# A change to a kernel

A Trainium2 kernel in Tile for eight cores. Each change is traced through the code before it is run; then its result is given, and at the end why.

## The inputs

From the reference program:

~~~python
kernel_name = 'mk_seq_postln_d2_jaxref_r8_34c032'
~~~

The reference program's inputs, by name, type and shape, before any split over the cores:

~~~text
L0_attn_hidden_states: bfloat16 [2, 512, 512]
L0_attn_Wq: bfloat16 [4096, 512]
L0_attn_bq: bfloat16 [4096]
L0_attn_Wk: bfloat16 [1024, 512]
L0_attn_bk: bfloat16 [1024]
L0_attn_Wv: bfloat16 [1024, 512]
L0_attn_bv: bfloat16 [1024]
L0_attn_Wo: bfloat16 [512, 4096]
L0_attn_M: bfloat16 [8, 128, 128]
L0_attn_z: bfloat16 [8, 128]
L0_ffn_w_gate: bfloat16 [1376, 512]
L0_ffn_w_up: bfloat16 [1376, 512]
L0_ffn_w_down: bfloat16 [512, 1376]
L1_attn_Wqkv: bfloat16 [512, 384]
L1_attn_bqkv: bfloat16 [384]
L1_attn_Wo: bfloat16 [128, 512]
L1_attn_bo: bfloat16 [512]
L1_ffn_w_gate: bfloat16 [1376, 512]
L1_ffn_w_up: bfloat16 [1376, 512]
L1_ffn_w_down: bfloat16 [512, 1376]
~~~

## The kernel

This version passes the check below.

~~~python
import concourse.bass as bass
from concourse import mybir
from concourse.masks import make_identity
A = mybir.AluOpType
AF = mybir.ActivationFunctionType
BF = mybir.dt.bfloat16
F32 = mybir.dt.float32
I8 = mybir.dt.int8
ALL = ("core_a", "core_b", "hbm")
ROWS = (96, 76)
WIDE = (768, 640)
TRUNC = 0.5 - 2.0**-16
EPS_HI = 137.0 * 2.0**-27
EPS_LO = 1e-6 - EPS_HI
def input_shard_spec():
    return {
        "L0_attn_hidden_states": ("core_a", ("core_b", "hbm"), None),
        "L0_attn_Wq": (ALL, None),
        "L0_attn_bq": (ALL,),
        "L0_attn_Wo": (None, ALL),
        "L0_attn_M": (ALL, None, None),
        "L0_attn_z": (ALL, None),
        "L0_ffn_w_gate": (ALL, None),
        "L0_ffn_w_up": (ALL, None),
        "L0_ffn_w_down": (ALL, None),
        "L1_ffn_w_gate": (ALL, None),
        "L1_ffn_w_up": (ALL, None),
        "L1_ffn_w_down": (ALL, None),
    }
def kernel(tc, ins, outs):
    nc = tc.nc
    V, S, G, T, SP = nc.vector, nc.scalar, nc.gpsimd, nc.tensor, nc.sync
    out = outs[0]
    with tc.sbuf_pool(name="sb", bufs=1) as sb, tc.psum_pool(
        name="tp", bufs=2
    ) as tpp, tc.psum_pool(name="acc", bufs=5) as accp, tc.psum_pool(
        name="wm", bufs=1
    ) as warmpool:
        def tile(shape, dt, name):
            return sb.tile(shape, dt, name=name)
        class Gathered:
            def __init__(self, name, dst, dst_ap, src_ap, **kw):
                self.dst = dst
                self.sem = tc.alloc_semaphore(name)
                G.remote_dma_broadcast_einops(dst_ap, src_ap, remote_sem=self.sem, **kw)
            def wait(self, eng, sixteen):
                eng.wait_ge(self.sem, sixteen, synchronizes=[eng.lower_ap(self.dst[:])])
        def acc(name):
            return accp.tile([128, 512], F32, name=name, tag="acc")
        def tp():
            return tpp.tile([128, 1024], BF, name="tpt", tag="tp")
        def vcopy(o, i):
            V.tensor_copy(o, i)
        def scopy(o, i):
            S.activation(o, i, AF.Copy)
        xo = tile([128, 512], BF, "xo")
        wq = tile([128, 512], BF, "wq")
        wo = tile([128, 4, 512], BF, "wo")
        m_sb = tile([128, 128], BF, "m_sb")
        z_sb = tile([128, 1], BF, "z_sb")
        bq_sb = tile([128, 128], BF, "bq_sb")
        wn = {}
        for layer in (0, 1):
            for i in range(2):
                wn[layer, i] = tile([ROWS[i], 2, 512], BF, f"w{layer}gu{i}")
            wn[layer, "down"] = tile([64, 1376], BF, f"w{layer}down")
        wqkv = tile([128, 4, 384], BF, "wqkv")
        wo1 = tile([128, 512], BF, "wo1")
        bqk = tile([128, 3], BF, "bqk")
        bo = tile([1, 512], BF, "bo")
        zeros = tile([128, 512], BF, "zeros")
        ones = tile([128, 512], BF, "ones")
        V.memset(zeros[:], 0.0)
        G.memset(bq_sb[:], 0.0)
        G.memset(bq_sb[32:33, :], 1.0)
        G.memset(ones[:], 1.0)
        xr = ins["L0_attn_hidden_states"][:, :, :].flatten_outer_dims()
        SP.dma_start(out=xo[:, 0:256], in_=xr[:, 0:256])
        S.dma_start(out=xo[:, 256:512], in_=xr[:, 256:512])
        SP.dma_start(out=wo[:], in_=ins["L0_attn_Wo"][:, :].rearrange("(t p) c -> p t c", p=128))
        S.dma_start(out=wq[:], in_=ins["L0_attn_Wq"][0:128, :])
        SP.dma_start(out=bq_sb[0:1, :], in_=ins["L0_attn_bq"][0:128].unsqueeze(0))
        SP.dma_start(out=z_sb[:], in_=ins["L0_attn_z"][:, :].rearrange("o d -> d o"))
        SP.dma_start(out=m_sb[:], in_=ins["L0_attn_M"][0])
        def load_gu(layer, i):
            r0 = (0, 96)[i]
            for a, nm in enumerate(("gate", "up")):
                SP.dma_start(out=wn[layer, i][:, a, :], in_=ins[f"L{layer}_ffn_w_{nm}"][r0 : r0 + ROWS[i], :])
        def load_down(layer):
            wd = ins[f"L{layer}_ffn_w_down"][:, :].rearrange("p (r j) -> p r j", r=8)
            SP.dma_start(out=wn[layer, "down"][:, 0:768].rearrange("p (r j) -> p r j", r=8), in_=wd[:, :, 0:96])
            SP.dma_start(out=wn[layer, "down"][:, 768:1376].rearrange("p (r j) -> p r j", r=8), in_=wd[:, :, 96:172])
        def hold(*ts):
            for t in ts:
                V.memset(t[0:1, 0:1] if len(t.shape) == 2 else t[0:1, 0, 0:1], 0.0)
        WO = [tile([128, 8, 256], BF, f"WO{h}") for h in range(2)]
        WGU = {}
        WD = {}
        for layer in (0, 1):
            for i in range(2):
                WGU[layer, i] = tile([128, 8, WIDE[i]], BF, f"W{layer}gu{i}")
            WD[layer] = [tile([128, 8, 6, 64], BF, f"W{layer}downA"), tile([128, 8, 5, 64], BF, f"W{layer}downB")]
        KT = tile([128, 8, 128], BF, "KT")
        VW = [tile([128, 8, 256], BF, f"VW{h}") for h in range(2)]
        RT = tile([128, 8, 128], BF, "RT")
        OUT = [tile([128, 8, 256], BF, f"OUT{h}") for h in range(2)]
        wjunk = tile([128, 16], BF, "wjunk")
        WJ = tile([128, 8, 16], BF, "WJ")
        t16 = T.to_reg(16)
        sp16 = SP.to_reg(16)
        G.memset(wjunk[:], 0.0)
        ident = tile([128, 128], BF, "ident")
        make_identity(nc, ident[:])
        eps = tile([128, 1], F32, "eps")
        epsv = tile([128, 1], BF, "epsv")
        G.memset(epsv[:], 0.0)
        G.memset(epsv[0:1, :], EPS_HI)
        G.memset(epsv[32:33, :], EPS_LO)
        minus1 = tile([128, 1], F32, "minus1")
        V.memset(minus1[:], -1.0)
        dum = tile([128, 1], F32, "dum")
        V.memset(eps[:], 1e-5)
        V.memset(dum[:], 0.0)
        with tc.manual_schedule():
            def table(f):
                S.activation(dum[:], dum[:], f)
            def warm(n, w=512):
                for _ in range(n):
                    T.matmul(warmp[:, 0:w], zeros[:, 0:128], zeros[:, 0:w], start=True, stop=True)
            warmp = warmpool.tile([128, 512], F32, name="warmp")
            table(AF.Exp)
            for layer in (0, 1):
                G.memset(WGU[layer, 1][:, :, 608:640], 0.0)
            gWJ = Gathered("warm", WJ, WJ[:], wjunk[:], repeat="R p f -> S p R f")
            warm(6)
            def transpose4(src, dst, evac):
                p = tp()
                for k in range(4):
                    T.transpose(p[:, k * 128 : (k + 1) * 128], src[:, k * 128 : (k + 1) * 128], ident[:])
                evac(dst, p[:, 0:512])
            def transpose_x(xb, xT, fill=0, after=None):
                for h in range(2):
                    if h:
                        warm(fill, 256)
                    p = tp()
                    for k in (2 * h, 2 * h + 1):
                        T.transpose(p[:, k * 128 : (k + 1) * 128], xb[:, k * 128 : (k + 1) * 128], ident[:])
                    if after:
                        after(h)
                    V.tensor_copy(xT[:, h * 256 : h * 256 + 256], p[:, h * 256 : h * 256 + 256])
            def prep_gu(layer, i, evac):
                src, n = wn[layer, i], ROWS[i]
                p = tp()
                for a in range(2):
                    for k in range(4):
                        T.transpose(p[:, (a * 4 + k) * n : (a * 4 + k + 1) * n], src[:, a, k * 128 : (k + 1) * 128], ident[0:n, 0:n])
                st = tile([128, 8 * n], BF, f"s{layer}gu{i}")
                evac(st[:], p[:, 0 : 8 * n])
                dst = WGU[layer, i][:, :, 0 : 8 * n].rearrange("p k (r j) -> p k r j", r=8)
                src = st[:].rearrange("p (k j) -> p k j", k=8)
                def send(lo, hi):
                    return Gathered(f"gu{layer}{i}{lo}", WGU[layer, i], dst[:, :, :, lo:hi], src[:, :, lo:hi],
                                    repeat="R p k j -> S p k R j")
                return send
            def prep_d(layer, evac):
                src = wn[layer, "down"]
                p = accp.tile([128, 1024], BF, name="dtp", tag="acc")
                for c in range(11):
                    n = 128 if c < 10 else 96
                    T.transpose(p[0:n, c * 64 : (c + 1) * 64], src[:, c * 128 : c * 128 + n], ident[0:64, 0:64])
                sa = tile([128, 384], BF, f"s{layer}da")
                sb_ = tile([128, 320], BF, f"s{layer}db")
                G.memset(sb_[64:128, 256:320], 0.0)
                evac(sa[:], p[:, 0:384])
                evac(sb_[:, 0:256], p[:, 384:640])
                evac(sb_[0:96, 256:320], p[0:96, 640:704])
                return [lambda i=i, w=w, s=s: Gathered(f"d{layer}{i}", w, w[:].rearrange("p r c j -> p r (c j)"), s[:],
                                                       repeat="R p f -> S p R f")
                        for i, (w, s) in enumerate(zip(WD[layer], (sa, sb_)))]
            wqT = tile([128, 512], BF, "wqT")
            XT = [tile([128, 8, 2, 128], BF, f"XT{h}") for h in range(2)]
            xTo = [tile([128, 256], BF, f"xTo{h}") for h in range(2)]
            gX = []
            for h in range(2):
                p = tp()
                for k in range(2):
                    T.transpose(p[:, k * 128 : (k + 1) * 128], xo[:, h * 256 + k * 128 : h * 256 + (k + 1) * 128], ident[:])
                vcopy(xTo[h][:], p[:, 0:256])
                gX.append(Gathered(f"x{h}", XT[h], XT[h][:].rearrange("p r k t -> p r (k t)"), xTo[h][:],
                                   repeat="R p f -> S p R f"))
            hold(wn[0, 0], wn[0, 1], wn[0, "down"])
            load_gu(0, 0)
            load_gu(0, 1)
            load_down(0)
            pq, e, sig, pn, pden, den, ret, woT = ({} for _ in range(8))
            def q_part(j, h):
                if h == 0:
                    pq[j] = acc("pq")[:, 0:256]
                    T.matmul(pq[j], bq_sb[:], ones[:, 0:256], start=True, stop=False)
                    return
                for k in range(2):
                    T.matmul(pq[j], wqT[:, (2 * h - 2 + k) * 128 : (2 * h - 1 + k) * 128], XT[h - 1][:, 2 * j : 2 * j + 2, k, :],
                             start=False, stop=(h == 2 and k == 1))
            def exp_part(j):
                e[j] = tile([128, 256], F32, f"e{j}")
                S.activation(e[j][:], pq[j], AF.Exp, bias=minus1[:])
            def sig_part(j):
                sig[j] = tile([128, 256], BF, f"sig{j}")
                V.scalar_tensor_tensor(sig[j][:], e[j][:], 1.0, pq[j], A.min, A.max)
            def eps_part(j):
                pn[j] = acc("pn")
                pden[j] = tpp.tile([128, 2], F32, name="pden", tag="tp")
                T.matmul(pden[j][:, 0:1], ones[:, 0:128], epsv[:], start=True, stop=False)
            def num_part(j):
                for c in range(2):
                    if c:
                        T.matmul(pden[j][:, 1:2], ones[:, 0:128], epsv[:], start=True, stop=False)
                    T.matmul(pden[j][:, c : c + 1], sig[j][:, c * 128 : (c + 1) * 128], z_sb[:], start=False, stop=True)
                for c in range(2):
                    T.matmul(pn[j][:, c * 128 : (c + 1) * 128], sig[j][:, c * 128 : (c + 1) * 128], m_sb[:],
                             start=True, stop=True)
            def den_part(j):
                den[j] = tile([128, 2], F32, f"den{j}")
                V.reciprocal(den[j][:], pden[j][:, 0:2])
            def scale_part(j, eng):
                ret[j] = tile([128, 2, 128], BF, f"ret{j}")
                if eng is S:
                    for c in range(2):
                        S.activation(ret[j][:, c, :], pn[j][:, c * 128 : (c + 1) * 128], AF.Copy, scale=den[j][:, c : c + 1])
                else:
                    V.tensor_tensor(ret[j][:], pn[j][:, 0:256].rearrange("p (h e) -> p h e", h=2),
                                    den[j][:].unsqueeze(2).broadcast_to((128, 2, 128)), A.mult)
            def ret_transpose(j, evac):
                p = accp.tile([128, 1024], BF, name="rtp", tag="acc")
                for c in range(2):
                    T.transpose(p[:, c * 128 : (c + 1) * 128], ret[j][:, c, :], ident[:])
                evac(retT[:, j * 256 : (j + 1) * 256], p[:, 0:256])
            def prep_wo(h):
                p = tpp.tile([128, 256], F32, name="pwo", tag="tp")
                for t in range(2):
                    for g in range(4):
                        T.matmul(p[:, t * 128 : (t + 1) * 128], wo[:, 2 * h + t, g * 128 : (g + 1) * 128], ident[:],
                                 start=(g == 0), stop=(g == 3))
                woT[h] = tile([128, 256], BF, f"woT{h}")
                (scopy, vcopy)[h](woT[h][:], p[:])
            def send_wo(h):
                return Gathered(f"wo{h}", WO[h], WO[h][:], woT[h][:], repeat="R p f -> S p R f")
            retT = tile([128, 1024], BF, "retT")
            warm(2)
            transpose4(wq, wqT[:], scopy)
            for j in range(4):
                q_part(j, 0)
            pid = T.snap(T.partition_id())
            base = T.snap((pid // 4) * 4)
            prep_wo(0)
            gWO = [send_wo(0)]
            gX[0].wait(T, t16)
            for j in range(4):
                q_part(j, 1)
            prep_wo(1)
            gWO.append(send_wo(1))
            gX[1].wait(T, t16)
            for j in range(4):
                q_part(j, 2)
                exp_part(j)
            for j in range(4):
                eps_part(j)
                sig_part(j)
                num_part(j)
                if j == 1:
                    den_part(0)
                    scale_part(0, S)
                if j == 2:
                    den_part(1)
                    scale_part(1, S)
                    warm(1, 128)
            den_part(2)
            scale_part(2, S)
            den_part(3)
            scale_part(3, V)
            warm(1, 256)
            ret_transpose(0, scopy)
            warm(1, 128)
            ret_transpose(1, scopy)
            warm(1, 128)
            ret_transpose(2, vcopy)
            ret_transpose(3, vcopy)
            gRT = Gathered("a2a", RT, RT[:], retT[:].rearrange("p (s t) -> p s t", s=8), rearrange="R p S t -> S p R t")
            arrivals = {}
            table(AF.Sqrt)
            arrivals[0, 0] = [prep_gu(0, 0, vcopy)(0, 96)]
            arrivals[0, 1] = [prep_gu(0, 1, vcopy)(0, 76)]
            arrivals[0, "down"] = [f() for f in prep_d(0, scopy)]
            warm(2)
            po = [acc("po0"), acc("po1")]
            HS = (slice(0, 256), slice(256, 512))
            for h in range(2):
                T.matmul(po[h][:, 0:256], ident[:], xo[:, HS[h]], start=True, stop=False)
            gWO[0].wait(T, t16)
            gWO[1].wait(T, t16)
            gRT.wait(T, t16)
            for h in range(2):
                for r in range(8):
                    T.matmul(po[h][:, 0:256], RT[:, r, :], WO[h][:, r, :], start=False, stop=(r == 7))
            class Norm:
                def __init__(self, name, ys):
                    self.name, self.ys = name, ys
                    self.st = tile([128, 2, 6], F32, name + "st")
                    self.mv = tile([128, 2], F32, name + "mv")
                    self.rs = tile([128, 1], F32, name + "rs")
                def stats(self, h):
                    V.bn_stats(self.st[:, h, :], self.ys[h])
                def finish(self, fill=0, parts=None):
                    warm(fill)
                    xb = tile([128, 512], BF, self.name + "xb")
                    V.bn_aggr(self.mv[:], self.st[:].rearrange("p a b -> p (a b)"))
                    S.activation(self.rs[:], self.mv[:, 1:2], AF.Sqrt, bias=eps[:])
                    V.reciprocal(self.rs[:], self.rs[:])
                    if not parts:
                        nm = tile([128, 1], F32, self.name + "nm")
                        V.scalar_tensor_tensor(nm[:], self.mv[:, 0:1], -1.0, self.rs[:], A.mult, A.mult)
                        S.activation(xb[:, HS[1]], self.ys[1], AF.Identity, bias=nm[:], scale=self.rs[:])
                    for y, c in parts or [(self.ys[0], 0)]:
                        V.tensor_scalar(xb[:, c : c + y.shape[1]], y, self.mv[:, 0:1], self.rs[:], A.subtract, A.mult)
                    return xb
                def residual(self):
                    xf = tile([128, 512], F32, self.name + "xf")
                    for h in range(2):
                        V.tensor_scalar(xf[:, HS[h]], self.ys[h], self.mv[:, 0:1], self.rs[:], A.subtract, A.mult)
                    return xf
            ln0 = Norm("l0", [p[:, 0:256] for p in po])
            ln0.stats(0)
            ln0.stats(1)
            x1b = ln0.finish(6)
            table(AF.Silu)
            hold(wn[1, 0], wqkv, bqk, wo1, wn[1, 1], wn[1, "down"], bo)
            load_gu(1, 0)
            SP.dma_start(out=wqkv[:], in_=ins["L1_attn_Wqkv"][:, :].rearrange("(t p) c -> p t c", p=128))
            SP.dma_start(out=bqk[:], in_=ins["L1_attn_bqkv"][:].rearrange("(a d) -> d a", d=128))
            SP.dma_start(out=wo1[:], in_=ins["L1_attn_Wo"][:, :])
            load_gu(1, 1)
            load_down(1)
            SP.dma_start(out=bo[:], in_=ins["L1_attn_bo"][:].unsqueeze(0))
            GROUPS = ((0, 3), (3, 6), (6, 9), (9, 11))
            def ffn(layer, xb):
                xT = tile([128, 512], BF, f"xT{layer}")
                pd = []
                def residual(h):
                    if layer == 1:
                        pd.append(acc(f"pd{h}"))
                        T.matmul(pd[h][:, 0:256], ident[:], xb[:, HS[h]], start=True, stop=False)
                transpose_x(xb, xT, after=residual)
                if layer == 0:
                    res["x1f"] = ln0.residual()
                inter = []
                q, s, q8, io = {}, {}, {}, {}
                for a in arrivals[layer, 0]:
                    a.wait(T, t16)
                ps = {}
                def gate_up(g, a):
                    c0, c1 = GROUPS[g]
                    p = ps[g, a] = acc("pgu")
                    for c in range(c0, c1):
                        w, cc = (WGU[layer, 0], c) if c < 6 else (WGU[layer, 1], c - 6)
                        for k in range(4):
                            T.matmul(p[:, (c - c0) * 128 : (c - c0 + 1) * 128], w[:, a * 4 + k, cc * 128 : (cc + 1) * 128],
                                     xT[:, k * 128 : (k + 1) * 128], start=(k == 0), stop=(k == 3))
                def size(g):
                    return 128 * (GROUPS[g][1] - GROUPS[g][0])
                def silu(g):
                    s[g] = tile([128, 384], F32, f"sg{g}")[:, 0 : size(g)]
                    S.activation(s[g], ps[g, 0][:, 0 : size(g)], AF.Silu, scale=1.0 / 128 if layer == 0 else 1.0)
                def mult(g):
                    inter.append(tile([128, 3, 128], BF, f"inter{layer}{g}"))
                    io[g] = inter[g][:].rearrange("p c t -> p (c t)")[:, 0 : size(g)]
                    if layer == 0:
                        q[g] = tile([128, 384], F32, f"q{g}")[:, 0 : size(g)]
                    V.tensor_tensor(io[g] if layer else q[g], ps[g, 1][:, 0 : size(g)], s[g], A.mult)
                def sign(g):
                    s[g] = tile([128, 384], F32, f"sn{g}")[:, 0 : size(g)]
                    S.activation(s[g], q[g], AF.Sign)
                def trunc_clip(g):
                    q8[g] = tile([128, 384], I8, f"q8{g}")[:, 0 : size(g)]
                    V.scalar_tensor_tensor(q8[g], s[g], -TRUNC, q[g], A.mult, A.add)
                def widen(g):
                    V.tensor_scalar(io[g], q8[g], 128.0, None, A.mult)
                after_mult = (
                    ((sign, 0), (trunc_clip, 0)),
                    ((sign, 1), (widen, 0), (trunc_clip, 1)),
                    ((widen, 1),),
                    ((sign, 3), (trunc_clip, 2), (widen, 2), (trunc_clip, 3), (widen, 3)),
                )
                for g in range(4):
                    if g == 2:
                        for a in arrivals[layer, 1]:
                            a.wait(T, t16)
                    gate_up(g, 0)
                    silu(g)
                    if layer == 0 and g == 3:
                        sign(2)
                    gate_up(g, 1)
                    mult(g)
                    if layer == 0:
                        for step, n in after_mult[g]:
                            step(n)
                table(AF.Sqrt)
                down = arrivals[layer, "down"]
                if layer == 0:
                    pd = [acc("pd0"), acc("pd1")]
                    order = [(0, 0), (0, 1), (1, 0), (1, 1), (0, 2), (1, 2), (0, 3), (1, 3)]
                else:
                    order = [(h, g) for h in range(2) for g in range(4)]
                    down[1].wait(T, t16)
                down[0].wait(T, t16)
                for h, g in order:
                    if layer == 0 and (h, g) == (0, 2):
                        down[1].wait(T, t16)
                    for c in range(*GROUPS[g]):
                        n = 128 if c < 10 else 96
                        w, cc = (WD[layer][0], c) if c < 6 else (WD[layer][1], c - 6)
                        T.matmul(pd[h][:, 0:256], inter[g][0:n, c - GROUPS[g][0], :], w[0:n, 4 * h : 4 * h + 4, cc, :],
                                 start=(layer == 0 and c == 0), stop=(c == 10))
                return pd
            res = {}
            pd = ffn(0, x1b)
            sn = tile([128, 512], F32, "sn")
            dq = tile([128, 512], I8, "dq")
            y1 = tile([128, 512], F32, "y1")
            ln1 = Norm("l1", [y1[:, c] for c in HS])
            for h in range(2):
                S.activation(sn[:, HS[h]], pd[h][:, 0:256], AF.Sign)
            for h in range(2):
                V.scalar_tensor_tensor(dq[:, HS[h]], sn[:, HS[h]], -TRUNC, pd[h][:, 0:256], A.mult, A.add)
            for h in range(2):
                V.tensor_tensor(y1[:, HS[h]], dq[:, HS[h]], res["x1f"][:, HS[h]], A.add)
            for h in range(2):
                ln1.stats(h)
            send1 = [prep_gu(1, 0, scopy), prep_gu(1, 1, scopy)]
            arrivals[1, 0] = [send1[0](0, 48)]
            x2b = ln1.finish(8)
            table(AF.Exp)
            x2T = tile([128, 512], BF, "x2T")
            transpose_x(x2b, x2T)
            pvw = [acc("pvw0"), acc("pvw1")]
            for h in range(2):
                T.matmul(pvw[h][:, 0:256], ones[0:1, 0:128], bo[:, HS[h]], start=True, stop=False)
            pk = acc("pk")
            for k in range(4):
                T.matmul(pk[:, 0:128], wqkv[:, k, 128:256], x2T[:, k * 128 : (k + 1) * 128], start=(k == 0), stop=(k == 3))
            pv = acc("pv")
            for k in range(4):
                T.matmul(pv[:, 0:128], wqkv[:, k, 256:384], x2T[:, k * 128 : (k + 1) * 128], start=(k == 0), stop=(k == 3))
            pqq = acc("pqq")
            for k in range(4):
                T.matmul(pqq[:, 0:128], wqkv[:, k, 0:128], x2T[:, k * 128 : (k + 1) * 128], start=(k == 0), stop=(k == 3))
            kT = tile([128, 128], BF, "kT")
            vT = tile([128, 128], BF, "vT")
            qT = tile([128, 128], BF, "qT")
            V.tensor_scalar(kT[:], pk[:, 0:128], bqk[:, 1:2], None, A.add)
            gK = Gathered("k", KT, KT[:], kT[:], repeat="R p f -> S p R f")
            S.activation(vT[:], pv[:, 0:128], AF.Identity, bias=bqk[:, 2:3])
            V.tensor_scalar(qT[:], pqq[:, 0:128], bqk[:, 0:1], 128.0**-0.5, A.add, A.mult)
            gVW = []
            for h, evac in enumerate((scopy, vcopy)):
                T.matmul(pvw[h][:, 0:256], vT[:], wo1[:, HS[h]], start=False, stop=True)
                vw = tile([128, 256], BF, f"vw{h}")
                evac(vw[:], pvw[h][:, 0:256])
                gVW.append(Gathered(f"vw{h}", VW[h], VW[h][:], vw[:], repeat="R p f -> S p R f"))
            arrivals[1, 0].append(send1[0](48, 96))
            arrivals[1, 1] = [send1[1](0, 76)]
            x2f = ln1.residual()
            send1 += prep_d(1, scopy)
            gK.wait(T, t16)
            psc = acc("psc")
            T.matmul(psc[:], qT[:], KT[:, bass.ds(base, 4), :], start=True, stop=True)
            arrivals[1, "down"] = [f() for f in send1[2:]]
            warm(3)
            nmx = tile([128, 1], F32, "nmx")
            V.tensor_reduce(nmx[:], psc[:], mybir.AxisListType.X, A.max, negate=True)
            P = tile([128, 512], BF, "P")
            rsum = tile([128, 1], F32, "rsum")
            for h in range(2):
                S.activation(P[:, HS[h]], psc[:, HS[h]], AF.Exp, bias=nmx[:])
            table(AF.Sqrt)
            PT = tile([128, 512], BF, "PT")
            transpose_x(P, PT, 2)
            prs = acc("prs")
            y2 = tile([128, 512], F32, "y2")
            ln2 = Norm("l2", [y2[:, c] for c in HS])
            pao = [acc("pao0"), acc("pao1")]
            for h in range(2):
                gVW[h].wait(T, t16)
                for k in range(4):
                    if h == 0 and k % 2 == 0:
                        for kk in (k, k + 1):
                            T.matmul(prs[:, 0:1], PT[:, kk * 128 : (kk + 1) * 128], ones[:, 0:1],
                                     start=(kk == 0), stop=(kk == 3))
                    T.matmul(pao[h][:, 0:256], PT[:, k * 128 : (k + 1) * 128], VW[h][:, bass.ds(base + k, 1), :],
                             start=(k == 0), stop=(k == 3))
            V.reciprocal(rsum[:], prs[:, 0:1])
            for h in range(2):
                V.scalar_tensor_tensor(y2[:, HS[h]], pao[h][:, 0:256], rsum[:], x2f[:, HS[h]], A.mult, A.add)
            for h in range(2):
                ln2.stats(h)
            x3b = ln2.finish(9)
            table(AF.Silu)
            pd = ffn(1, x3b)
            ln3 = Norm("l3", [p[:, 0:256] for p in pd])
            ln3.stats(0)
            ln3.stats(1)
            cuts = (0, 128, 256, 512)
            ob = ln3.finish(parts=[(ln3.ys[0][:, 0:128], 0), (ln3.ys[0][:, 128:256], 128), (ln3.ys[1], 256)])
            gOUT = [Gathered(f"fin{a}", OUT[a // 256], OUT[a // 256][:, :, a % 256 : (b - 1) % 256 + 1], ob[:, a:b],
                             repeat="R p f -> S p R f") for a, b in zip(cuts, cuts[1:])]
            of = out[:, :, :].flatten_outer_dims().rearrange("(r p) f -> p r f", p=128)
            gWJ.wait(SP, sp16)
            for h in range(2):
                for g in (gOUT[0:2], gOUT[2:3])[h]:
                    g.wait(SP, sp16)
                SP.dma_start(out=of[:, :, h * 256 : h * 256 + 256], in_=OUT[h][:])
~~~

## The check

Each version is built for the chip and then run in the instruction-level simulator with its race detector on. The run must end, and the outputs must be finite and agree with the reference within bounds. A version can fail by a data race, a semaphore race, a deadlock, NaN or inf, wrong values, a read of memory that it has not written, or a refusal by the build. The simulator fills memory that was never written with NaN and refuses most reads of bytes that still belong to an earlier tile. Tile gives a tile its slot at its first write; tiles of one tag take their slots in the order in which the code first writes them, while other ready work may be reordered; a deadlock over slots is found when the kernel is built.

## Change 1, to the kernel above

~~~diff
--- before.py
+++ after.py
@@ -8,7 +8,7 @@
 I8 = mybir.dt.int8
 ALL = ("core_a", "core_b", "hbm")
 ROWS = (96, 76)
-WIDE = (768, 640)
+JPAD = (96, 80)
 TRUNC = 0.5 - 2.0**-16
 EPS_HI = 137.0 * 2.0**-27
 EPS_LO = 1e-6 - EPS_HI
@@ -16,7 +16,6 @@
     return {
         "L0_attn_hidden_states": ("core_a", ("core_b", "hbm"), None),
         "L0_attn_Wq": (ALL, None),
-        "L0_attn_bq": (ALL,),
         "L0_attn_Wo": (None, ALL),
         "L0_attn_M": (ALL, None, None),
         "L0_attn_z": (ALL, None),
@@ -56,14 +55,13 @@
         xo = tile([128, 512], BF, "xo")
         wq = tile([128, 512], BF, "wq")
         wo = tile([128, 4, 512], BF, "wo")
-        m_sb = tile([128, 128], BF, "m_sb")
-        z_sb = tile([128, 1], BF, "z_sb")
-        bq_sb = tile([128, 128], BF, "bq_sb")
+        mz = tile([128, 130], BF, "mz")
+        bqm = tile([128, 128], BF, "bqm")
         wn = {}
         for layer in (0, 1):
             for i in range(2):
                 wn[layer, i] = tile([ROWS[i], 2, 512], BF, f"w{layer}gu{i}")
-            wn[layer, "down"] = tile([64, 1376], BF, f"w{layer}down")
+            wn[layer, "down"] = tile([64, 8, 176], BF, f"w{layer}down")
         wqkv = tile([128, 4, 384], BF, "wqkv")
         wo1 = tile([128, 512], BF, "wo1")
         bqk = tile([128, 3], BF, "bqk")
@@ -71,44 +69,45 @@
         zeros = tile([128, 512], BF, "zeros")
         ones = tile([128, 512], BF, "ones")
         V.memset(zeros[:], 0.0)
-        G.memset(bq_sb[:], 0.0)
-        G.memset(bq_sb[32:33, :], 1.0)
-        G.memset(ones[:], 1.0)
+        G.memset(bqm[:], 0.0)
+        V.memset(ones[:], 1.0)
         xr = ins["L0_attn_hidden_states"][:, :, :].flatten_outer_dims()
-        SP.dma_start(out=xo[:, 0:256], in_=xr[:, 0:256])
-        S.dma_start(out=xo[:, 256:512], in_=xr[:, 256:512])
+        wqr = ins["L0_attn_Wq"][0:128, :]
+        SP.dma_start(out=wq[:, 0:256], in_=wqr[:, 0:256])
+        S.dma_start(out=wq[:, 256:512], in_=wqr[:, 256:512])
         SP.dma_start(out=wo[:], in_=ins["L0_attn_Wo"][:, :].rearrange("(t p) c -> p t c", p=128))
-        S.dma_start(out=wq[:], in_=ins["L0_attn_Wq"][0:128, :])
-        SP.dma_start(out=bq_sb[0:1, :], in_=ins["L0_attn_bq"][0:128].unsqueeze(0))
-        SP.dma_start(out=z_sb[:], in_=ins["L0_attn_z"][:, :].rearrange("o d -> d o"))
-        SP.dma_start(out=m_sb[:], in_=ins["L0_attn_M"][0])
+        S.dma_start(out=xo[:], in_=xr[:, :])
+        S.dma_start(out=mz[:, 0:128], in_=ins["L0_attn_M"][0])
+        SP.dma_start(out=mz[:, 128:129], in_=ins["L0_attn_z"][:, :].rearrange("o d -> d o"))
+        SP.dma_start(out=bqm[0:8, :], in_=ins["L0_attn_bq"][:].rearrange("(h c) -> h c", h=8)[:, 0:128])
         def load_gu(layer, i):
             r0 = (0, 96)[i]
             for a, nm in enumerate(("gate", "up")):
-                SP.dma_start(out=wn[layer, i][:, a, :], in_=ins[f"L{layer}_ffn_w_{nm}"][r0 : r0 + ROWS[i], :])
+                (S if (layer, i, a) == (0, 0, 1) else SP).dma_start(out=wn[layer, i][:, a, :], in_=ins[f"L{layer}_ffn_w_{nm}"][r0 : r0 + ROWS[i], :])
         def load_down(layer):
             wd = ins[f"L{layer}_ffn_w_down"][:, :].rearrange("p (r j) -> p r j", r=8)
-            SP.dma_start(out=wn[layer, "down"][:, 0:768].rearrange("p (r j) -> p r j", r=8), in_=wd[:, :, 0:96])
-            SP.dma_start(out=wn[layer, "down"][:, 768:1376].rearrange("p (r j) -> p r j", r=8), in_=wd[:, :, 96:172])
-        def hold(*ts):
+            SP.dma_start(out=wn[layer, "down"][:, :, 0:172], in_=wd)
+        def hold(eng, *ts):
             for t in ts:
-                V.memset(t[0:1, 0:1] if len(t.shape) == 2 else t[0:1, 0, 0:1], 0.0)
+                eng.memset(t[0:1, 0:1] if len(t.shape) == 2 else t[0:1, 0, 0:1], 0.0)
+        load_gu(0, 0)
         WO = [tile([128, 8, 256], BF, f"WO{h}") for h in range(2)]
         WGU = {}
         WD = {}
         for layer in (0, 1):
             for i in range(2):
-                WGU[layer, i] = tile([128, 8, WIDE[i]], BF, f"W{layer}gu{i}")
+                WGU[layer, i] = tile([128, 8, 8, JPAD[i]], BF, f"W{layer}gu{i}")
             WD[layer] = [tile([128, 8, 6, 64], BF, f"W{layer}downA"), tile([128, 8, 5, 64], BF, f"W{layer}downB")]
         KT = tile([128, 8, 128], BF, "KT")
         VW = [tile([128, 8, 256], BF, f"VW{h}") for h in range(2)]
-        RT = tile([128, 8, 128], BF, "RT")
+        MZ = tile([128, 8, 130], BF, "MZ")
         OUT = [tile([128, 8, 256], BF, f"OUT{h}") for h in range(2)]
         wjunk = tile([128, 16], BF, "wjunk")
         WJ = tile([128, 8, 16], BF, "WJ")
         t16 = T.to_reg(16)
         sp16 = SP.to_reg(16)
         G.memset(wjunk[:], 0.0)
+        V.memset(mz[:, 129:130], 0.0)
         ident = tile([128, 128], BF, "ident")
         make_identity(nc, ident[:])
         eps = tile([128, 1], F32, "eps")
@@ -130,7 +129,8 @@
             warmp = warmpool.tile([128, 512], F32, name="warmp")
             table(AF.Exp)
             for layer in (0, 1):
-                G.memset(WGU[layer, 1][:, :, 608:640], 0.0)
+                G.memset(WGU[layer, 1][:, :, :, 76:80], 0.0)
+                V.memset(wn[layer, "down"][:, :, 172:176], 0.0)
             gWJ = Gathered("warm", WJ, WJ[:], wjunk[:], repeat="R p f -> S p R f")
             warm(6)
             def transpose4(src, dst, evac):
@@ -156,7 +156,7 @@
                         T.transpose(p[:, (a * 4 + k) * n : (a * 4 + k + 1) * n], src[:, a, k * 128 : (k + 1) * 128], ident[0:n, 0:n])
                 st = tile([128, 8 * n], BF, f"s{layer}gu{i}")
                 evac(st[:], p[:, 0 : 8 * n])
-                dst = WGU[layer, i][:, :, 0 : 8 * n].rearrange("p k (r j) -> p k r j", r=8)
+                dst = WGU[layer, i]
                 src = st[:].rearrange("p (k j) -> p k j", k=8)
                 def send(lo, hi):
                     return Gathered(f"gu{layer}{i}{lo}", WGU[layer, i], dst[:, :, :, lo:hi], src[:, :, lo:hi],
@@ -166,41 +166,40 @@
                 src = wn[layer, "down"]
                 p = accp.tile([128, 1024], BF, name="dtp", tag="acc")
                 for c in range(11):
-                    n = 128 if c < 10 else 96
-                    T.transpose(p[0:n, c * 64 : (c + 1) * 64], src[:, c * 128 : c * 128 + n], ident[0:64, 0:64])
-                sa = tile([128, 384], BF, f"s{layer}da")
-                sb_ = tile([128, 320], BF, f"s{layer}db")
-                G.memset(sb_[64:128, 256:320], 0.0)
-                evac(sa[:], p[:, 0:384])
-                evac(sb_[:, 0:256], p[:, 384:640])
-                evac(sb_[0:96, 256:320], p[0:96, 640:704])
-                return [lambda i=i, w=w, s=s: Gathered(f"d{layer}{i}", w, w[:].rearrange("p r c j -> p r (c j)"), s[:],
+                    T.transpose(p[:, c * 64 : (c + 1) * 64], src[:, :, c * 16 : (c + 1) * 16], ident[0:64, 0:64])
+                sd = tile([128, 704], BF, f"s{layer}d")
+                evac(sd[:], p[:, 0:704])
+                sa, sb_ = sd[:, 0:384], sd[:, 384:704]
+                return [lambda i=i, w=w, s=s: Gathered(f"d{layer}{i}", w, w[:].rearrange("p r c j -> p r (c j)"), s,
                                                        repeat="R p f -> S p R f")
                         for i, (w, s) in enumerate(zip(WD[layer], (sa, sb_)))]
-            wqT = tile([128, 512], BF, "wqT")
-            XT = [tile([128, 8, 2, 128], BF, f"XT{h}") for h in range(2)]
-            xTo = [tile([128, 256], BF, f"xTo{h}") for h in range(2)]
-            gX = []
+            xT = tile([128, 512], BF, "x0T")
+            WQ = [tile([128, 8, 2, 128], BF, f"WQ{h}") for h in range(2)]
+            wqT = [tile([128, 256], BF, f"wqT{h}") for h in range(2)]
+            gQ = []
             for h in range(2):
                 p = tp()
                 for k in range(2):
-                    T.transpose(p[:, k * 128 : (k + 1) * 128], xo[:, h * 256 + k * 128 : h * 256 + (k + 1) * 128], ident[:])
-                vcopy(xTo[h][:], p[:, 0:256])
-                gX.append(Gathered(f"x{h}", XT[h], XT[h][:].rearrange("p r k t -> p r (k t)"), xTo[h][:],
+                    T.transpose(p[:, k * 128 : (k + 1) * 128], wq[:, h * 256 + k * 128 : h * 256 + (k + 1) * 128], ident[:])
+                vcopy(wqT[h][:], p[:, 0:256])
+                gQ.append(Gathered(f"q{h}", WQ[h], WQ[h][:].rearrange("p r k t -> p r (k t)"), wqT[h][:],
                                    repeat="R p f -> S p R f"))
-            hold(wn[0, 0], wn[0, 1], wn[0, "down"])
-            load_gu(0, 0)
+            gMZ = Gathered("mz", MZ, MZ[:], mz[:], repeat="R p f -> S p R f")
+            hold(G, wn[0, 1], wn[0, "down"])
             load_gu(0, 1)
             load_down(0)
             pq, e, sig, pn, pden, den, ret, woT = ({} for _ in range(8))
+            def q_bias(j):
+                pq[j] = acc("pq")[:, 0:256]
+                T.matmul(pq[j], bqm[:], ident[:, 2 * j : 2 * j + 2].unsqueeze(2).broadcast_to((128, 2, 128)),
+                         start=True, stop=False)
             def q_part(j, h):
-                if h == 0:
-                    pq[j] = acc("pq")[:, 0:256]
-                    T.matmul(pq[j], bq_sb[:], ones[:, 0:256], start=True, stop=False)
-                    return
-                for k in range(2):
-                    T.matmul(pq[j], wqT[:, (2 * h - 2 + k) * 128 : (2 * h - 1 + k) * 128], XT[h - 1][:, 2 * j : 2 * j + 2, k, :],
-                             start=False, stop=(h == 2 and k == 1))
+                for r in range(2):
+                    for k in range(2):
+                        T.matmul(pq[j][:, r * 128 : (r + 1) * 128], WQ[h][:, 2 * j + r, k, :],
+                                 xT[:, (2 * h + k) * 128 : (2 * h + k + 1) * 128], start=False, stop=False)
+                if h == 1:
+                    T.matmul(pq[j], ones[0:1, 0:128], ones[0:1, 0:256], start=False, stop=True)
             def exp_part(j):
                 e[j] = tile([128, 256], F32, f"e{j}")
                 S.activation(e[j][:], pq[j], AF.Exp, bias=minus1[:])
@@ -215,9 +214,10 @@
                 for c in range(2):
                     if c:
                         T.matmul(pden[j][:, 1:2], ones[:, 0:128], epsv[:], start=True, stop=False)
-                    T.matmul(pden[j][:, c : c + 1], sig[j][:, c * 128 : (c + 1) * 128], z_sb[:], start=False, stop=True)
+                    T.matmul(pden[j][:, c : c + 1], sig[j][:, c * 128 : (c + 1) * 128], MZ[:, 2 * j + c, 128:129],
+                             start=False, stop=True)
                 for c in range(2):
-                    T.matmul(pn[j][:, c * 128 : (c + 1) * 128], sig[j][:, c * 128 : (c + 1) * 128], m_sb[:],
+                    T.matmul(pn[j][:, c * 128 : (c + 1) * 128], sig[j][:, c * 128 : (c + 1) * 128], MZ[:, 2 * j + c, 0:128],
                              start=True, stop=True)
             def den_part(j):
                 den[j] = tile([128, 2], F32, f"den{j}")
@@ -242,27 +242,29 @@
                         T.matmul(p[:, t * 128 : (t + 1) * 128], wo[:, 2 * h + t, g * 128 : (g + 1) * 128], ident[:],
                                  start=(g == 0), stop=(g == 3))
                 woT[h] = tile([128, 256], BF, f"woT{h}")
-                (scopy, vcopy)[h](woT[h][:], p[:])
+                scopy(woT[h][:], p[:])
             def send_wo(h):
                 return Gathered(f"wo{h}", WO[h], WO[h][:], woT[h][:], repeat="R p f -> S p R f")
             retT = tile([128, 1024], BF, "retT")
             warm(2)
-            transpose4(wq, wqT[:], scopy)
+            transpose4(xo, xT[:], scopy)
             for j in range(4):
-                q_part(j, 0)
+                q_bias(j)
             pid = T.snap(T.partition_id())
             base = T.snap((pid // 4) * 4)
             prep_wo(0)
             gWO = [send_wo(0)]
-            gX[0].wait(T, t16)
+            gQ[0].wait(T, t16)
+            for j in range(4):
+                q_part(j, 0)
+            prep_wo(1)
+            gWO.append(send_wo(1))
+            send0 = prep_gu(0, 0, vcopy)
+            gQ[1].wait(T, t16)
             for j in range(4):
                 q_part(j, 1)
-            prep_wo(1)
-            gWO.append(send_wo(1))
-            gX[1].wait(T, t16)
-            for j in range(4):
-                q_part(j, 2)
                 exp_part(j)
+            gMZ.wait(T, t16)
             for j in range(4):
                 eps_part(j)
                 sig_part(j)
@@ -285,23 +287,22 @@
             warm(1, 128)
             ret_transpose(2, vcopy)
             ret_transpose(3, vcopy)
-            gRT = Gathered("a2a", RT, RT[:], retT[:].rearrange("p (s t) -> p s t", s=8), rearrange="R p S t -> S p R t")
             arrivals = {}
             table(AF.Sqrt)
-            arrivals[0, 0] = [prep_gu(0, 0, vcopy)(0, 96)]
-            arrivals[0, 1] = [prep_gu(0, 1, vcopy)(0, 76)]
-            arrivals[0, "down"] = [f() for f in prep_d(0, scopy)]
-            warm(2)
+            arrivals[0, 0] = [send0(0, 48)]
+            arrivals[0, 1] = [send0(48, 96)]
+            arrivals[0, 2] = [prep_gu(0, 1, vcopy)(0, 76)]
+            send_d = prep_d(0, scopy)
+            arrivals[0, "down"] = [f() for f in send_d]
             po = [acc("po0"), acc("po1")]
             HS = (slice(0, 256), slice(256, 512))
             for h in range(2):
                 T.matmul(po[h][:, 0:256], ident[:], xo[:, HS[h]], start=True, stop=False)
             gWO[0].wait(T, t16)
             gWO[1].wait(T, t16)
-            gRT.wait(T, t16)
             for h in range(2):
                 for r in range(8):
-                    T.matmul(po[h][:, 0:256], RT[:, r, :], WO[h][:, r, :], start=False, stop=(r == 7))
+                    T.matmul(po[h][:, 0:256], retT[:, r * 128 : (r + 1) * 128], WO[h][:, r, :], start=False, stop=(r == 7))
             class Norm:
                 def __init__(self, name, ys):
                     self.name, self.ys = name, ys
@@ -333,14 +334,14 @@
             ln0.stats(1)
             x1b = ln0.finish(6)
             table(AF.Silu)
-            hold(wn[1, 0], wqkv, bqk, wo1, wn[1, 1], wn[1, "down"], bo)
+            hold(V, wn[1, 0], wqkv, bqk, bo, wo1, wn[1, 1], wn[1, "down"])
             load_gu(1, 0)
             SP.dma_start(out=wqkv[:], in_=ins["L1_attn_Wqkv"][:, :].rearrange("(t p) c -> p t c", p=128))
             SP.dma_start(out=bqk[:], in_=ins["L1_attn_bqkv"][:].rearrange("(a d) -> d a", d=128))
+            SP.dma_start(out=bo[:], in_=ins["L1_attn_bo"][:].unsqueeze(0))
             SP.dma_start(out=wo1[:], in_=ins["L1_attn_Wo"][:, :])
             load_gu(1, 1)
             load_down(1)
-            SP.dma_start(out=bo[:], in_=ins["L1_attn_bo"][:].unsqueeze(0))
             GROUPS = ((0, 3), (3, 6), (6, 9), (9, 11))
             def ffn(layer, xb):
                 xT = tile([128, 512], BF, f"xT{layer}")
@@ -354,8 +355,6 @@
                     res["x1f"] = ln0.residual()
                 inter = []
                 q, s, q8, io = {}, {}, {}, {}
-                for a in arrivals[layer, 0]:
-                    a.wait(T, t16)
                 ps = {}
                 def gate_up(g, a):
                     c0, c1 = GROUPS[g]
@@ -363,7 +362,7 @@
                     for c in range(c0, c1):
                         w, cc = (WGU[layer, 0], c) if c < 6 else (WGU[layer, 1], c - 6)
                         for k in range(4):
-                            T.matmul(p[:, (c - c0) * 128 : (c - c0 + 1) * 128], w[:, a * 4 + k, cc * 128 : (cc + 1) * 128],
+                            T.matmul(p[:, (c - c0) * 128 : (c - c0 + 1) * 128], w[:, a * 4 + k, :, cc * 16 : (cc + 1) * 16],
                                      xT[:, k * 128 : (k + 1) * 128], start=(k == 0), stop=(k == 3))
                 def size(g):
                     return 128 * (GROUPS[g][1] - GROUPS[g][0])
@@ -391,9 +390,8 @@
                     ((sign, 3), (trunc_clip, 2), (widen, 2), (trunc_clip, 3), (widen, 3)),
                 )
                 for g in range(4):
-                    if g == 2:
-                        for a in arrivals[layer, 1]:
-                            a.wait(T, t16)
+                    for a in arrivals.get((layer, g), ()):
+                        a.wait(T, t16)
                     gate_up(g, 0)
                     silu(g)
                     if layer == 0 and g == 3:
@@ -416,9 +414,8 @@
                     if layer == 0 and (h, g) == (0, 2):
                         down[1].wait(T, t16)
                     for c in range(*GROUPS[g]):
-                        n = 128 if c < 10 else 96
                         w, cc = (WD[layer][0], c) if c < 6 else (WD[layer][1], c - 6)
-                        T.matmul(pd[h][:, 0:256], inter[g][0:n, c - GROUPS[g][0], :], w[0:n, 4 * h : 4 * h + 4, cc, :],
+                        T.matmul(pd[h][:, 0:256], inter[g][:, c - GROUPS[g][0], :], w[:, 4 * h : 4 * h + 4, cc, :],
                                  start=(layer == 0 and c == 0), stop=(c == 10))
                 return pd
             res = {}
@@ -437,13 +434,13 @@
                 ln1.stats(h)
             send1 = [prep_gu(1, 0, scopy), prep_gu(1, 1, scopy)]
             arrivals[1, 0] = [send1[0](0, 48)]
+            pvw = [acc("pvw0"), acc("pvw1")]
+            for h in range(2):
+                T.matmul(pvw[h][:, 0:256], ones[0:1, 0:128], bo[:, HS[h]], start=True, stop=False)
             x2b = ln1.finish(8)
             table(AF.Exp)
             x2T = tile([128, 512], BF, "x2T")
             transpose_x(x2b, x2T)
-            pvw = [acc("pvw0"), acc("pvw1")]
-            for h in range(2):
-                T.matmul(pvw[h][:, 0:256], ones[0:1, 0:128], bo[:, HS[h]], start=True, stop=False)
             pk = acc("pk")
             for k in range(4):
                 T.matmul(pk[:, 0:128], wqkv[:, k, 128:256], x2T[:, k * 128 : (k + 1) * 128], start=(k == 0), stop=(k == 3))
@@ -467,7 +464,7 @@
                 evac(vw[:], pvw[h][:, 0:256])
                 gVW.append(Gathered(f"vw{h}", VW[h], VW[h][:], vw[:], repeat="R p f -> S p R f"))
             arrivals[1, 0].append(send1[0](48, 96))
-            arrivals[1, 1] = [send1[1](0, 76)]
+            arrivals[1, 2] = [send1[1](0, 76)]
             x2f = ln1.residual()
             send1 += prep_d(1, scopy)
             gK.wait(T, t16)
~~~

### Trace

1. Hunks in order.
- `WIDE` becomes `JPAD = (96, 80)`; `L0_attn_bq` leaves the shard spec.
- `m_sb`, `z_sb` merge into `mz` [128,130]; `bq_sb` becomes `bqm`; `w*down` becomes [64,8,176].
- Loads are reordered: `wq` in halves, `xo` whole, `bqm[0:8]`, `load_gu(0, 0)` early with one half on S; `hold` takes an engine.
- `WGU` becomes 4-D; `RT` is replaced by `MZ`; pad memsets change.
- `prep_gu`, `prep_d`: new index forms, one stage tile `sd`.
- Gather of x becomes gather of Wq (`WQ`, `gQ`) and of `mz` (`gMZ`); `q_bias` and `q_part` are rewritten; `num_part` reads `MZ`.
- `prep_wo` evacuates on S; `prep_gu(0, 0)` moves ahead of the `gQ[1]` wait.
- `gRT` and its wait go; `po` reads `retT`. The `arrivals` keys become groups.
- `gate_up` and the down projection use 16-wide chunks. The layer 1 `bo` load and `pvw` matmuls move earlier.

2. Bias shape. The passing code takes `[0:128]` of a core's `bq` shard. Without the spec entry the tensor is whole, as `L1_attn_bo` is. `rearrange("(h c) -> h c", h=8)[:, 0:128]` gives the first 128 entries of each eighth, so row h of `bqm` is what core h used to load. `G.memset(bqm[:], 0.0)` covers the other 120 rows, and the DMA overlaps it in rows 0:8, so Tile orders the pair.

3. Does `q_bias` compute the bias of the right head? The moving operand is `ident[:, 2j:2j+2]` broadcast to (128,2,128). For j=0, r=1 it holds a one only in row 1, so out[m, r, t] = `bqm[1, m]`. For j=3, r=1 it is row 7. The step of 0 is in a later dim and dim 0 still steps partitions, so the PSUM/SBUF partition rule of the Trainium skill (its SBUF page) is kept. The +1 formerly in row 32 is now `ones[0:1, 0:128]` by `ones[0:1, 0:256]`, a K=1 matmul of all ones. Its value matches.

4. `q_part` indices. `wqT[h][p, k*128+f]` is Wq[f, h*256+k*128+p]. `WQ[h][:, 2j+r, k, :]` as stationary has K = hidden, M = feature; the moving operand is `xT` block 2h+k, which `transpose4(xo, xT[:], scopy)` fills. Trips: h=0 uses blocks 0,1; h=1 uses 2,3. Each half-column write has `start=False`.
Could a start bit erase a sum? The only `start=True` in a `pq` bank is `q_bias`, which covers all 256 columns first; per the Trainium skill's PSUM page later matmuls add where the bit is set. Four `pq` tiles sit in four of five slots, so no bank is shared.

5. Retention read. `sig[j]` column block c now means head 2j+c over the local 128 tokens. `MZ[:, 2j+c, 0:128]` and `MZ[:, 2j+c, 128:129]` are that head's M and z. Column 129 is filled by `V.memset(mz[:, 129:130], 0.0)`, so the broadcast sends no unwritten bytes. `gMZ.wait(T, t16)` precedes `num_part(0)`.
`ret_transpose(j)` places head 2j+c at `retT[:, (2j+c)*128 ...]`, so `retT[:, r*128:(r+1)*128]` is head r as [e, token]; it meets `WO[h][:, r, :]`, rank r's rows. No exchange between cores is left to do, so dropping `gRT` loses no data. The read of `retT` is a local dependency on S and V copies, tracked by Tile.

6. Slots of tag `tp` (two). First writes: wq h=0, wq h=1, `transpose4`, `prep_wo(0)`, `prep_wo(1)`, `prep_gu(0,0)`, `pden` 0 to 3, `prep_gu(0,1)`. Each is evacuated by V or S in an instruction whose inputs stand earlier on T. S runs xT, woT0, woT1, then the exps; V runs wqT0, wqT1, the `s0gu0` copy, then sig. `prep_gu(0,0)` needs `wn[0, 0]`, whose loads wait on no hold.
Can T wait for a send that G holds behind T? G order is `gWJ`, `gQ` 0 and 1, `gMZ`, two holds, `wo0`, `wo1`. `gQ[1]` is ahead of `wo1`, and `wo0` needs only `prep_wo(0)`, which stands before `gQ[0].wait`. SP's `load_gu(0, 1)` follows the G hold, and the z load that `gMZ` needs is issued earlier. There is no cycle.

7. Gate and up layout. `WGU[0,0]` is [128, 8 (a,k), 8 ranks, 96]. Chunk cc reads `[:, a*4+k, :, cc*16:(cc+1)*16]`, 8×16 = 128 columns, ordered rank*16+jj. Group 0 (c 0..2) reads j 0..47; group 1 reads 48..95; group 2 reads cc 0..2 of the second tile; group 3 reads cc 3,4, j 48..79. Columns 76..79 are set by `G.memset(WGU[layer, 1][:, :, :, 76:80], 0.0)`.

8. Do the waits cover those reads? Layer 0: group 0 waits `send0(0, 48)`, group 1 `send0(48, 96)`, group 2 the second tile, which serves group 3 too. Layer 1: `arrivals[1, 0]` holds both halves, key (1,1) is absent and `.get` returns (), and `arrivals[1, 2]` covers groups 2 and 3. T's reads of j 0..47 can overlap remote writes of j 48..95, which are different bytes though interleaved. The pad memset and the remote j 0..75 writes are disjoint likewise. Each semaphore has one source set and one wait.

9. Down projection. Chunk c transposes `src[:, :, c*16:(c+1)*16]`, [64, 8×16], to [128, 64], rows rank*16+jj, the same order as `inter`. For c=0 this is j 0..15; c=6 gives j 96..111, matching the second tile's j offset; c=10 gives 160..175, where 172..175 were zeroed by the V memset in both layers, and the load writes `[:, :, 0:172]`. All 704 columns × 128 partitions of `p` are written, so `evac(sd[:], p[:, 0:704])` reads no stale bytes; 704 bf16 are 1408 B, inside one bank. Padded `inter` rows are silu(0)*0 = 0, so the full 128-row contraction stays finite and exact.

10. Are the new stationary operands legal? `w[:, a*4+k, :, ...]` as the left operand and the 3-D transpose input have two free dims with 128 elements. The SBUF page of the Trainium skill describes operands as step/count pairs of up to four dims, so the hardware encoding holds them. A builder check that demands a 2-D shape is not in the printed lines; this stays a small residue.

11. Layer 1 moves. `pvw0`, `pvw1` now come before `finish(8)`; the `acc` first-write order is still pd0, pd1, pvw0, pvw1, pk, pv, pqq, five live after pd is consumed by `dq`. `bo` is loaded before `wo1` and is held by V, and the matmul waits for its DMA. No slot wait points forward.

12. Space. `WQ` equals the old `XT`, `MZ` exceeds `RT` by 32 B, each down tile grows by 64 B, `sd` equals the two old stages. Growth is negligible.

13. Weighing. No step ended in a fault. The riskiest new access is group 0 reading `WGU[0, 0]` while the second half still arrives; `dst[:, :, :, lo:hi]` with the per-group `a.wait(T, t16)` closes it, since bytes and waits match. The remaining doubt is builder acceptance of the 3-D stationary forms. The forecast is that this version passes.

Verdict before the run: it passes the check (chance of passing: 82 in 100).

### Result

The version was refused by the build.

~~~text
AssertionError: matmul: the stationary operand (lhsT) lowers to [[1408, 64], [176, 8], [1, 16]], which must be a [K, M] pattern with exactly one free dimension (got 3 dims including the partition dim); slice or rearrange lhsT so its free dims merge (the compiler back end: "RHS AP can only have one free dimension")
~~~

## Trying a fix

The stationary operand may have one free dimension. The printed pattern is `src[:, :, c * 16 : (c + 1) * 16]` in `prep_d`: 1408 = 8*176 steps the 64 partitions, 176 steps eight ranks, 1 steps 16 columns. Change 1's 16-wide chunks leave gaps between ranks, so the last two dimensions cannot merge. `gate_up` has the same slip, [96, 8] or [80, 8] before [1, 16]. Both need 128 columns that merge into one free dimension, in one shared order, with group 0 still readable after the first half. Storing ranks inside each arrival piece does this: 8*48 = 384 columns are exactly groups 0 and 1, three chunks each, and 8*80 = 640 are the last five. Flat chunks over all 96 would make group 0 need both halves. The down weights take the same three pieces.

~~~diff
--- before.py
+++ after.py
@@ -62,5 +62,5 @@
             for i in range(2):
                 wn[layer, i] = tile([ROWS[i], 2, 512], BF, f"w{layer}gu{i}")
-            wn[layer, "down"] = tile([64, 8, 176], BF, f"w{layer}down")
+            wn[layer, "down"] = tile([64, 1408], BF, f"w{layer}down")
         wqkv = tile([128, 4, 384], BF, "wqkv")
         wo1 = tile([128, 512], BF, "wo1")
@@ -87,5 +87,7 @@
         def load_down(layer):
             wd = ins[f"L{layer}_ffn_w_down"][:, :].rearrange("p (r j) -> p r j", r=8)
-            SP.dma_start(out=wn[layer, "down"][:, :, 0:172], in_=wd)
+            for lo, hi, w in ((0, 48, 48), (48, 96, 48), (96, 172, 80)):
+                piece = wn[layer, "down"][:, 8 * lo : 8 * (lo + w)].rearrange("p (r j) -> p r j", r=8)
+                SP.dma_start(out=piece[:, :, 0 : hi - lo], in_=wd[:, :, lo:hi])
         def hold(eng, *ts):
             for t in ts:
@@ -97,5 +99,5 @@
         for layer in (0, 1):
             for i in range(2):
-                WGU[layer, i] = tile([128, 8, 8, JPAD[i]], BF, f"W{layer}gu{i}")
+                WGU[layer, i] = tile([128, 2 - i, 8, 8 * JPAD[i] // (2 - i)], BF, f"W{layer}gu{i}")
             WD[layer] = [tile([128, 8, 6, 64], BF, f"W{layer}downA"), tile([128, 8, 5, 64], BF, f"W{layer}downB")]
         KT = tile([128, 8, 128], BF, "KT")
@@ -130,6 +132,6 @@
             table(AF.Exp)
             for layer in (0, 1):
-                G.memset(WGU[layer, 1][:, :, :, 76:80], 0.0)
-                V.memset(wn[layer, "down"][:, :, 172:176], 0.0)
+                G.memset(WGU[layer, 1][:, 0, :, :].rearrange("p k (r j) -> p k r j", r=8)[:, :, :, 76:80], 0.0)
+                V.memset(wn[layer, "down"][:, 768:1408].rearrange("p (r j) -> p r j", r=8)[:, :, 76:80], 0.0)
             gWJ = Gathered("warm", WJ, WJ[:], wjunk[:], repeat="R p f -> S p R f")
             warm(6)
@@ -157,8 +159,8 @@
                 st = tile([128, 8 * n], BF, f"s{layer}gu{i}")
                 evac(st[:], p[:, 0 : 8 * n])
-                dst = WGU[layer, i]
                 src = st[:].rearrange("p (k j) -> p k j", k=8)
                 def send(lo, hi):
-                    return Gathered(f"gu{layer}{i}{lo}", WGU[layer, i], dst[:, :, :, lo:hi], src[:, :, lo:hi],
+                    dst = WGU[layer, i][:, lo // 48, :, :].rearrange("p k (r j) -> p k r j", r=8)
+                    return Gathered(f"gu{layer}{i}{lo}", WGU[layer, i], dst[:, :, :, 0 : hi - lo], src[:, :, lo:hi],
                                     repeat="R p k j -> S p k R j")
                 return send
@@ -167,5 +169,5 @@
                 p = accp.tile([128, 1024], BF, name="dtp", tag="acc")
                 for c in range(11):
-                    T.transpose(p[:, c * 64 : (c + 1) * 64], src[:, :, c * 16 : (c + 1) * 16], ident[0:64, 0:64])
+                    T.transpose(p[:, c * 64 : (c + 1) * 64], src[:, c * 128 : (c + 1) * 128], ident[0:64, 0:64])
                 sd = tile([128, 704], BF, f"s{layer}d")
                 evac(sd[:], p[:, 0:704])
@@ -361,7 +363,7 @@
                     p = ps[g, a] = acc("pgu")
                     for c in range(c0, c1):
-                        w, cc = (WGU[layer, 0], c) if c < 6 else (WGU[layer, 1], c - 6)
+                        w, half, cc = (WGU[layer, 0], c // 3, c % 3) if c < 6 else (WGU[layer, 1], 0, c - 6)
                         for k in range(4):
-                            T.matmul(p[:, (c - c0) * 128 : (c - c0 + 1) * 128], w[:, a * 4 + k, :, cc * 16 : (cc + 1) * 16],
+                            T.matmul(p[:, (c - c0) * 128 : (c - c0 + 1) * 128], w[:, half, a * 4 + k, cc * 128 : (cc + 1) * 128],
                                      xT[:, k * 128 : (k + 1) * 128], start=(k == 0), stop=(k == 3))
                 def size(g):
~~~

Every transpose input in `prep_d` and every weight in `gate_up` now has one run of 128 columns. Orders match by piece: (rank, 48), (rank, 48), (rank, 80), with the last four of each 80 zeroed on both sides. The totals stay 768, 640 and 1408 columns, and the waits still match the halves. New risks are the indexed rearranged views and the unit dimension. A second fault in the new bias or early-prepared weights could have been hidden by the refusal. Chance of passing: 77 in 100.

The patched version passed the check.

The run confirms that contiguous stationary operands in both `prep_d` and `gate_up` are accepted and that the piece orders agree within the check's bounds; the patched version was not run on a chip. The patch cures the fault for the check and adds no wait. It gives up the single down load, now three DMAs, and keeps the half-sends. The `gate_up` hunk was not tested alone.

## Why change 1 failed

The deciding rule comes from the message: a matmul's stationary operand, which for a transpose is its data input, must lower to exactly one free dimension. The Trainium skill's SBUF page describes operands in general as up to four dims; the build's rule is narrower. Before the change these lines were safe because both slices started at column `cc * 128` or `c * 128` and took one contiguous run of 128 columns (96 in the last down chunk).

On a chip. The build refuses this version, so no program exists and nothing reaches a chip.

The trace in hindsight. Step 10 went wrong. It named both operands, then closed with "the hardware encoding holds them", taking the general four-dim description as permission for TensorE's stationary operand, and left the builder's check as "a small residue". Its phrase "demands a 2-D shape" also misses the point: what counts is whether the free dims merge after lowering. Steps 7 and 9 checked which values those slices select, not the lowered pattern.

The printed code gave a warning: in the passing kernel every strided operand of a matmul, such as `XT[h - 1][:, 2 * j : 2 * j + 2, k, :]` and `w[0:n, 4 * h : 4 * h + 4, cc, :]`, is a moving operand, while every lhsT and transpose input is a single run. The change put strided forms on the stationary side for the first time. The exact limit is written only in the message.

Step 13 repeated the error: it said that no step ended in a fault and called the overlapping read of `WGU[0, 0]` the riskiest new access. The patched version keeps that overlap, in blocks of their own per half, and passes.

To carry over. When a change re-lays weights so that a matmul's lhsT or a transpose's input is sliced across two free dims, lower it to step/count pairs and check that the free dims merge into one; a strided form accepted as the moving operand proves nothing for the stationary one.
